# A change to a kernel

A Trainium2 kernel in raw Bass. Each change is traced through the code before it is run; then its result is given, and at the end why.

## The inputs

The reference program's inputs, by name, type and shape:

~~~text
x: float32 [128, 32, 512]
itok_B_0_15: int32 [128]
itok_B_3_7: int32 [128]
L0_cond_weights: float32 [16, 32, 32]
L0_ffn_W_base: float32 [512, 512]
L0_ffn_b_base: float32 [512]
L0_ffn_W_gate: float32 [8, 512]
L0_ffn_A: float32 [8, 16, 512]
L0_ffn_B: float32 [8, 512, 16]
L1_cond_A: float32 [8, 512, 16]
L1_cond_B: float32 [8, 16, 512]
L1_ffn_gate_w: float32 [16, 512]
L1_ffn_bias: float32 [16]
L1_ffn_Wg: float32 [16, 256, 512]
L1_ffn_Wu: float32 [16, 256, 512]
L1_ffn_Wd: float32 [16, 512, 256]
L1_ffn_Sg: float32 [256, 512]
L1_ffn_Su: float32 [256, 512]
L1_ffn_Sd: float32 [512, 256]
~~~

## The kernel

This version passes the check below. Parts that the changes do not touch are left out, as marked.

~~~python
from contextlib import ExitStack
import concourse.bass as bass
from concourse import mybir
F32 = mybir.dt.float32
F32R = mybir.dt.float32r
I32 = mybir.dt.int32
U32 = mybir.dt.uint32
ALU = mybir.AluOpType
ACT = mybir.ActivationFunctionType
AX = mybir.AxisListType
P = 128
BATCH, SEQ, D = 128, 32, 512
TOK = BATCH * SEQ
NT = TOK // P
BPT = P // SEQ
KC = D // P
E0, K0, R = 8, 2, 16
E1, K1, I1 = 16, 4, 256
IC = I1 // P
NE = E1 + 1
NA = 8
GU = 2 * I1
REGION = TOK + P
SPARE = E1
NS = TOK * K1 // P + SPARE
ROWS = E1 * REGION + SPARE * P
U = 4
V = 8
ROW = R + 4
A_COL, W_COL, T_COL = R, R + 1, R + 2
AHEAD = 5
def adaln_ffn_kernel(nc, x, cond, adapters, batch_adapters, cond_w, base_w, base_b, gate_lora0, lora_b0, adapter_b,
                     adapter_a, gate1, bias1, gate_up, down, out):
    q_rows = nc.dram_tensor("q_rows", [ROWS, ROW], F32).ap()
    t_rows = nc.dram_tensor("t_rows", [TOK, ROW], F32).ap()
    acc = nc.dram_tensor("acc", [TOK + (1 + U) * P, D], F32).ap()
    xr = x.rearrange("b s d -> (b s) d")
    outr = out.rearrange("b s d -> (b s) d")
    with ExitStack() as ctx:
        def sb(name, shape, dt=F32):
            return ctx.enter_context(nc.sbuf_tensor(name, shape, dt))
        def sem(name):
            return ctx.enter_context(nc.semaphore(name))
        bank = [ctx.enter_context(nc.psum_tensor(f"bank{i}", [P, 512], F32)) for i in range(8)]
# ... lines 45 to 54 left out
        row_t = sb("row_t", [P, V, ROW])
# ... lines 56 to 60 left out
        def sb1(name, shape, dt=F32):
            return first_use.enter_context(nc.sbuf_tensor(name, shape, dt))
        wd_raw = sb1("wd_raw", [P, NE * IC, D])
        stage = [sb1(f"stage{b}", [P, KC, GU])[:, :, :] for b in range(2)]
        with nc.sbuf_tensor("base_w_hi", [P, KC, D], F32R) as base_w_hi:
# ... lines 66 to 76 left out
        cond_row = sb1("cond_row", [P, NT], U32)
# ... lines 78 to 81 left out
        base_w_lo = sb1("base_w_lo", [P, KC, D], F32R)
# ... lines 83 to 100 left out
        yT_hi = sb1("yT_hi", [P, 2, KC, P], F32R)
        yT_lo = sb1("yT_lo", [P, 2, KC, P], F32R)
        hw = sb1("hw", [P, E0, R])
        hwT_hi = sb1("hwT_hi", [P, P], F32R)
        hwT_lo = sb1("hwT_lo", [P, P], F32R)
# ... lines 106 to 113 left out
        exp0 = sb1("exp0", [P, K0])
# ... lines 115 to 118 left out
        exp1 = sb1("exp1", [P, E1])
# ... lines 120 to 126 left out
        mask = sb1("mask", [P, 2, E1], F32R)
        rk = sb1("rk", [P, E1])
        rowno = sb1("rowno", [P, E1])
        iota_s = sb1("iota_s", [1, NS])
        ge = sb1("ge", [1, NS, E1])
        ts = yT[0:1, :, :, :].rearrange("p s c t -> p (s c t)")[:, 0:4 * NS].rearrange("p (a n) -> p a n", a=4)
        first_use.close()
        wd_lo = sb("wd_lo", [P, NE * IC, D], F32R)
        tok_i = sb("tok_i", [P, U], U32)
        qxT = sb("qxT", [P, 2, P])
        sg = sb("sg", [P, 2, I1])
        z = sb("z", [P, 2, I1])
        z_hi = sb("z_hi", [P, 2, IC, P], F32R)
        z_lo = sb("z_lo", [P, 2, IC, P], F32R)
        y_sb = sb("y_sb", [P, U, D])
        m_tile = sb("m_tile", [P, 2, GU])
        behind = 3 * KC * GU - U - 2 * (P + 2 * I1 + 2 * IC * P + GU) - U * D
        sb("behind", [P, behind])
        wd_hi = sb("wd_hi", [P, NE * IC, D], F32R)
        sums = m_all[:, 0:V, :]
        s = {n: sem(n) for n in (
            "made", "consts", "cond_in", "small_in", "cond_row", "gl0_in", "base_w_in", "lb0_in", "ab_in", "aa_in",
            "split_hi", "split_lo", "gate_q_mm", "gate_q_ready", "ci_ready", "bd_ready", "xb_ready",
            "hwT_hi", "yT_mm", "yT_ready", "yT_hi", "yT_lo", "h_mm", "d_ready", "exp0", "r0_step", "hw_ready", "hwT_mm",
            "hwT_lo", "base_mm", "r_mm", "x1_ready", "x1T_mm", "x1T_ready", "q_mm", "qT_ready", "s_mm", "exp1", "r1_step", "w_ready", "mask_ready", "rank_mm", "rank_step",
            "rank_done", "row_step", "rows_ready", "wd_in", "zeros_out",
            "m_mm", "m_ready", "t_step", "pad_ready", "tables", "pads", "spare_out", "wd_hi", "wd_lo",
            "qx_ready", "qx_mm", "qxT_ready", "gu_mm", "silu", "z_ready", "z_hi", "z_lo", "m_tile",
            "y_mm", "y_ready", "tok_ready", "out_ready",
            "dve_held", "pool_held")}
        def ring(name, n):
            return [sem(f"{name}{i}") for i in range(n)]
        x_in, w_in, x1_out, scat, t_out = (ring(n, U) for n in ("x_in", "w_in", "x1_out", "scat", "t_out"))
        st_in = ring("st_in", 3)
        row_in = ring("row_in", V)
        added = ring("added", U)
        a_in = ring("a_in", V)
        o_out = ring("o_out", V)
        Y, X1T, HT, H, R0, R1, Q, QT = bank
        RB = (R0, R1)
        FB = (H, R0, R1)
        EARLY = {NT - 4: 0, NT - 3: 1, NT - 1: 2, NT: 3, NT + 1: 4, NT + 2: 5, NT + 3: 6}
        rank_ps = HT[:, P:P + 2 * E1]
        s_ps, q_ps = QT[:, 0:E1], QT[:, E1:E1 + R]
        b_qx, b_gu, b_y = Y, (X1T, HT), (Q, QT, R0, R1)
        def back(u, p, lag, n):
            d = p - lag
            return u + d // n, d % n
        def live(u, p, n, count):
            return not isinstance(u, int) or 0 <= n * u + p < count
        def late(u, p, n, k):
            return not isinstance(u, int) or n * u + p >= k
        def adds(u, p):
            return 16 * (V // U * u + p // U) + 16
        def passes(eng, n, count, lag, lead, body, most_lead=None, after_lead=None, start=None):
            first = -(-(lag + n) // n)
            last = (count - (lead if most_lead is None else most_lead)) // n
            for i in range(-lead if start is None else start, first * n):
                body(i // n, i % n)
                if i == 0 and after_lead:
                    after_lead()
            with eng.Fori(first, last) as u:
                for p in range(n):
                    body(u, p)
            for i in range(last * n, count + lag):
                body(i // n, i % n)
        def stage_of(e):
            if e < 4:
                return e % 2, 16 * (e // 2) + 16
            b = (e + 1) % 3
            return b, 16 * ((e + 1) // 3) + (0 if b == 2 else 16)
        block = ctx.enter_context(nc.Block())
        @block.sync
        def _(sp):
            def step(u, p):
                t = U * u + p
                if live(u, p, U, NT):
                    if late(u, p, U, U):
                        sp.wait_ge(s["x1_ready"], t - U + 1)
                    sp.dma_start(xt[:, p, :], xr[bass.ts(t, P), :]).then_inc(x_in[p], 16)
                    if isinstance(u, int) and t == 0:
                        sp.dma_start(gl0_sb[:, :, :], gate_lora0).then_inc(s["gl0_in"], 16)
                        sp.wait_ge(s["cond_in"], 16 * BPT)
                        sp.dma_start(stage[1], base_w).then_inc(s["base_w_in"], 16)
                    if isinstance(u, int) and t == 1:
                        sp.dma_start(lb0_sb[:, :], lora_b0).then_inc(s["lb0_in"], 16)
                        sp.dma_start(ab_sb[:, :, :], adapter_b).then_inc(s["ab_in"], 16)
                        sp.dma_start(aa_sb[:, :, :], adapter_a).then_inc(s["aa_in"], 16)
                        sp.dma_start(g1_sb[:, :, :], gate1).then_inc(s["aa_in"], 16)
                        sp.wait_ge(s["made"], 7)
                        sp.dma_start(acc[TOK:TOK + P, :], zero_tile[:, :]).then_inc(s["zeros_out"], 16)
                        sp.wait_ge(s["consts"], 5)
                        for n in range(SPARE):
                            sp.dma_start(q_rows[E1 * REGION + n * P:E1 * REGION + (n + 1) * P, :],
                                         pad_row[:, 1 + n % U, :]).then_inc(s["spare_out"], 16)
                    if isinstance(u, int) and t == U - 1:
                        sp.wait_ge(s["split_lo"], 1)
                        sp.wait_ge(s["split_hi"], 1)
                        for b in range(2):
                            sp.dma_start(stage[b], gate_up[b]).then_inc(st_in[b], 16)
                v, w = back(u, p, 2, U)
                if live(v, w, U, NT):
                    sp.dma_start(wd_raw[:, bass.ds(U * v + w, 1), :], down[:, bass.ds(U * v + w, 1), :])\
                        .then_inc(s["wd_in"], 16)
                v, w = back(u, p, 6, U)
                if live(v, w, U, NT):
                    sp.wait_ge(s["x1_ready"], U * v + w + 1)
                    sp.dma_start(acc[bass.ts(U * v + w, P), :], x1[:, w, :]).then_inc(x1_out[w], 16)
                    sp.wait_ge(s["w_ready"], U * v + w + 1)
                    sp.dma_start(t_rows[bass.ts(U * v + w, P), :], rows[:, w, 0, :]).then_inc(t_out[w], 16)
            passes(sp, U, NT, 6, 0, step)
            for n in range(NT, NE * IC):
                sp.dma_start(wd_raw[:, n, :], down[:, n, :]).then_inc(s["wd_in"], 16)
            with sp.Fori(4, (NE + 1) // 3) as u:
                for b in range(3):
                    sp.wait_ge(s["m_mm"], 3 * u + b - 3)
                    sp.dma_start(stage[b], gate_up[3 * u + b - 1]).then_inc(st_in[b], 16)
            sp.wait_ge(s["tables"], 3)
            sp.wait_ge(s["pads"], 16 * E1)
# ... lines 246 to 249 left out
            def free_row(t, u, p, n):
                if late(u, p, V, V) or n:
                    sp.wait_ge(s["qx_ready"], t - V + 1)
                    sp.wait_ge(s["tok_ready"], t - V + 1)
            def tile_step(u, p):
                t = V * u + p
                free_row(t, u, p, 0)
                row = sp.value_load(tile_row[0:1, bass.ds(t, 1)], min_val=0, max_val=ROWS - P)
                sp.dma_start(row_t[:, p, :], q_rows[bass.ds(row, P), :]).then_inc(row_in[p], 16)
            passes(sp, V, NS, 0, 0, tile_step)
            def load_shared(u, p):
                t = V * u + p
                sp.wait_ge(s["qx_ready"], NS + t - V + 1)
                if isinstance(u, int) and t < V:
                    sp.wait_ge(s["tok_ready"], NS + t - V + 1)
                sp.dma_start(row_t[:, p, :], t_rows[bass.ts(t, P), :]).then_inc(row_in[p], 16)
            def load_sums(u, p):
                sp.dma_start(sums[:, p, :], acc[bass.ts(V * u + p, P), :]).then_inc(a_in[p], 16)
            def store_out(u, p):
                t = V * u + p
                sp.wait_ge(s["out_ready"], t + 1)
                sp.dma_start(outr[bass.ts(t, P), :], sums[:, p, :]).then_inc(o_out[p], 16)
# ... lines 272 to 276 left out
            def last_step(u, p):
                v, w = back(u, p, 1 - V, V)
                if live(v, w, V, NT) and late(u, p, V, 1):
                    load_shared(v, w)
                v, w = back(u, p, -AHEAD, V)
                if live(v, w, V, NT):
                    if late(v, w, V, V):
                        sp.wait_ge(o_out[w], 16 * v)
                    load_sums(v, w)
                v, w = back(u, p, 1, V)
                if live(v, w, V, NT):
                    store_out(v, w)
# ... lines 289 to 292 left out
        def _(pool):
            def fill(dst, **how):
                return pool.iota(dst, allow_small_or_imprecise_dtypes=True, **how)
# ... lines 296 to 300 left out
            pool.memset(zero_tile[:, :], 0.0).then_inc(s["made"], 1)
# ... lines 302 to 316 left out
            def gather_cond(u, p):
                if late(u, p, U, U):
                    pool.wait_ge(s["bd_ready"], U * u + p - U + 1)
                pool.tensor_copy(cidx[:, p:p + 1], cond_row[:, bass.ds(U * u + p, 1)]).then_inc(s["ci_ready"], 1)
                pool.wait_ge(s["ci_ready"], U * u + p + 1)
                pool.sem_inc(s["pool_held"])
                pool.indirect_dma_start(
                    out=wrow[:, p, :], out_offset=None, in_=cond_w,
                    in_offset=bass.IndirectOffsetOnAxis(ap=cidx[:, p:p + 1], axis=0)).then_inc(w_in[p], 16)
# ... lines 326 to 367 left out
            def add_step(u, p):
# ... lines 369 to 371 left out
                for d in range(1, U):
                    v, w = back(u, p, d, V)
                    if late(u, p, V, d):
                        pool.wait_ge(added[w % U], adds(v, w) + new)
                pool.wait_ge(s["tok_ready"], t + 1)
                pool.wait_ge(s["y_ready"], t + 1)
                pool.sem_inc(s["pool_held"])
# ... lines 379 to 383 left out
        def _(act):
            for b in range(BPT):
                act.dma_start(cond_i[b * SEQ:(b + 1) * SEQ, :], cond[b:b + 1, :].broadcast_to([SEQ, NT]))\
                    .then_inc(s["cond_in"], 16)
            act.wait_ge(s["cond_in"], 16 * BPT)
            for b in range(BPT):
                act.dma_start(adapter_i[b * SEQ:(b + 1) * SEQ, :], adapters[b:b + 1, :].broadcast_to([SEQ, NT]))\
                    .then_inc(s["small_in"], 16)
            act.dma_start(base_b_sb[:, :], base_b.rearrange("(a d) -> a d", a=1).broadcast_to([P, D]))\
                .then_inc(s["small_in"], 16)
            act.dma_start(bias_sb[:, :], bias1.rearrange("(a d) -> a d", a=1).broadcast_to([P, E1]))\
                .then_inc(s["small_in"], 16)
            act.dma_start(batch_i[:, :], batch_adapters.rearrange("(a d) -> a d", a=1).broadcast_to([P, BATCH]))\
                .then_inc(s["small_in"], 16)
            act.wait_ge(s["base_w_in"], 16)
            act.copy(base_w_hi[:, :, :], stage[1]).then_inc(s["split_hi"], 1)
            def load_stage(e):
                b = stage_of(e)[0]
                act.dma_start(stage[b], gate_up[e]).then_inc(st_in[b], 16)
            def fold(e):
                act.wait_ge(s["m_mm"], e + 1)
                act.copy(m_all[:, e, :], (H if e < 3 else FB[e % 3])[:, :]).then_inc(s["m_ready"], 1)
            def step(u, p):
                i = U * u + p if isinstance(u, int) else None
                if i == NT:
                    act.wait_ge(s["base_mm"], NT)
                    load_stage(4)
                if i is not None and i > NT:
# ... lines 412 to 414 left out
                if live(v, w, U, NT):
                    t = U * v + w
                    act.wait_ge(s["hwT_mm"], t + 1)
                    if late(v, w, U, 1):
                        act.wait_ge(s["r_mm"], t)
                    act.copy(hwT_hi[:, :], HT[:, 0:P]).then_inc(s["hwT_hi"], 1)
                if live(u, p, U, NT):
                    act.wait_ge(s["d_ready"], U * u + p + 1)
                    act.activation(exp0[:, :], d0[:, :], ACT.Exp, accum_out=sum0[:, 0:1]).then_inc(s["exp0"], 1)
                v, w = back(u, p, -1, U)
                if live(v, w, U, NT):
                    t = U * v + w
                    act.wait_ge(s["yT_mm"], t + 1)
                    if late(v, w, U, 2):
                        act.wait_ge(s["base_mm"], t - 1)
                    act.copy(yT[:, w % 2, :, :].rearrange("p c t -> p (c t)"), Y[:, :]).then_inc(s["yT_ready"], 1)
                    act.copy(yT_hi[:, w % 2, :, :].rearrange("p c t -> p (c t)"), Y[:, :]).then_inc(s["yT_hi"], 1)
                v, w = back(u, p, 2, U)
                if live(v, w, U, NT):
                    t = U * v + w
                    act.wait_ge(s["x1T_mm"], t + 1)
                    if late(v, w, U, 1):
                        act.wait_ge(s["q_mm"], t)
                    act.copy(x1T[:, :, :].rearrange("p c t -> p (c t)"), X1T[:, :]).then_inc(s["x1T_ready"], 1)
                if i in EARLY and i < NT:
                    fold(EARLY[i])
                    load_stage((2, 3, 5)[EARLY[i]])
                v, w = back(u, p, 3, U)
                if live(v, w, U, NT):
                    t = U * v + w
                    act.wait_ge(s["s_mm"], t + 1)
                    if late(v, w, U, 1):
                        act.wait_ge(s["mask_ready"], t)
                    act.activation(exp1[:, :], s_ps, ACT.Exp, scale=-1.0).then_inc(s["exp1"], 1)
                    if late(v, w, U, U):
                        act.wait_ge(scat[w], 16 * K1 * v)
# ... lines 451 to 456 left out
            def first_gate():
                act.wait_ge(s["gate_q_mm"], 1)
                act.copy(gate_q[:, 0:E1], Q[:, 0:E1]).then_inc(s["gate_q_ready"], 1)
            passes(act, U, NT, 3, 1, step, after_lead=first_gate)
            def high(e):
                act.copy(wd_hi[:, bass.ds(2 * e, 2), :], wd_raw[:, bass.ds(2 * e, 2), :]).then_inc(s["wd_hi"], 1)
            for e in (5, 6, 7):
                fold(e)
                load_stage(e + 3)
            act.wait_ge(s["wd_in"], 16 * NE * IC)
            act.wait_ge(s["pad_ready"], 1)
            act.wait_ge(s["t_step"], 12)
            act.wait_ge(s["zeros_out"], 16)
            for p in range(U):
                act.wait_ge(added[p], 16)
            act.wait_ge(s["row_step"], NT)
            act.wait_ge(s["rows_ready"], NT)
            for p in range(U):
                act.wait_ge(scat[p], 16 * K1 * (NT // U))
                act.wait_ge(x1_out[p], 16 * (NT // U))
                act.wait_ge(t_out[p], 16 * (NT // U))
            for e in range(8, NE):
                fold(e)
                if e == 11:
                    act.wait_ge(s["tables"], 3)
                for n in range(3 * (e - 8), min(3 * (e - 8) + 3, NE)):
                    high(n)
            def silu(t, i, p):
                act.wait_ge(s["gu_mm"], t + 1)
                if i is None or i >= 2:
                    act.wait_ge(s["z_ready"], t - 1)
                act.activation(sg[:, p % 2, :], b_gu[p % 2][:, 0:I1], ACT.Silu).then_inc(s["silu"], 1)
            def z_high(t, i, p):
                act.wait_ge(s["z_ready"], t + 1)
                if i is None or i >= 2:
                    act.wait_ge(s["y_mm"], t - 1)
                act.copy(z_hi[:, p % 2, :, :].rearrange("p c t -> p (c t)"), z[:, p % 2, :]).then_inc(s["z_hi"], 1)
            def turned(t, i, p):
                act.wait_ge(s["qx_mm"], t + 1)
                if i is None or i >= 2:
                    act.wait_ge(s["gu_mm"], t - 1)
                act.copy(qxT[:, p % 2, :], b_qx[:, 0:P]).then_inc(s["qxT_ready"], 1)
            def index(u, p):
                return V * u + p if isinstance(u, int) else None
            def tile_step(u, p):
                t = V * u + p
                if live(u, p, V, NS):
                    silu(t, index(u, p), p)
                v, w = back(u, p, 1, V)
                if live(v, w, V, NS):
                    z_high(V * v + w, index(v, w), w)
                v, w = back(u, p, -1, V)
                if live(v, w, V, NS):
                    turned(V * v + w, index(v, w), w)
                v, w = back(u, p, 2, V)
                if live(v, w, V, NS):
                    act.wait_ge(s["y_mm"], V * v + w + 1)
                    if late(v, w, V, U):
                        act.wait_ge(added[w % U], adds(v, w))
                    act.activation(y_sb[:, w % U, :], b_y[w % U][:, :], ACT.Copy, scale=row_t[:, w, W_COL:W_COL + 1])\
                        .then_inc(s["y_ready"], 1)
            def last_step(u, p):
                t = NS + V * u + p
                if live(u, p, V, NT):
                    silu(t, None, p)
                v, w = back(u, p, 1, V)
                if live(v, w, V, NT):
                    z_high(NS + V * v + w, None, w)
                v, w = back(u, p, -1, V)
                if live(v, w, V, NT):
                    turned(NS + V * v + w, None, w)
            def step(u, p):
                tile_step(u, p)
                i = V * u + p - NS if isinstance(u, int) else -V
                if i >= -1:
                    last_step(i // V, i % V)
# ... lines 533 to 535 left out
        def _(pe):
            def mm(o, lhsT, rhs, start, stop):
                return pe.matmul(o, lhsT, rhs, start=start, stop=stop)
            def mm_split(o, left, right, start, stop):
                mm(o, left[0], right[0], start, False)
                mm(o, left[1], right[0], False, False)
                return mm(o, left[0], right[1], False, stop)
            def fold(e, bank, b, loaded):
                pe.wait_ge(st_in[b], loaded)
                for c in range(KC):
                    last = mm(bank[:, :], aa_sb[:, c, :], stage[b][:, c, :], c == 0, c == KC - 1)
                last.then_inc(s["m_mm"], 1)
            def step(u, p):
# ... lines 549 to 559 left out
                if live(u, p, U, NT):
# ... lines 561 to 566 left out
                    if i is not None and i - 1 in EARLY:
                        pe.wait_ge(s["m_ready"], EARLY[i - 1] + 1)
                    for c in range(KC):
                        last = mm(H[:, 0:E0 + E0 * R], yT[:, p % 2, c, :], gl0_sb[:, c, :], c == 0, c == KC - 1)
                    last.then_inc(s["h_mm"], 1)
                v, w = back(u, p, -1, U)
                if live(v, w, U, NT):
# ... lines 574 to 576 left out
                    if late(v, w, U, 1):
                        pe.wait_ge(s["yT_lo"], t)
                    for c in range(KC):
                        last = mm(Y[:, c * P:(c + 1) * P], xt[:, w, c * P:(c + 1) * P],
                                  bd[:, w % 2, :, :].rearrange("p b d -> p (b d)"), True, True)
                    last.then_inc(s["yT_mm"], 1)
                v, w = back(u, p, 1, U)
                if live(v, w, U, NT):
                    t = U * v + w
                    pe.wait_ge(s["hw_ready"], t + 1)
                    if late(v, w, U, 1):
                        pe.wait_ge(s["hwT_lo"], t)
                    if late(v, w, U, 4):
                        pe.wait_ge(s["rank_done"], t - 3)
                    pe.transpose(HT[:, 0:P], hw[:, :, :].rearrange("p e r -> p (e r)"), ident[:, :])\
                        .then_inc(s["hwT_mm"], 1)
                v, w = back(u, p, 2, U)
                if live(v, w, U, NT):
                    t = U * v + w
                    pe.wait_ge(s["x1_ready"], t + 1)
                    if late(v, w, U, 1):
                        pe.wait_ge(s["x1T_ready"], t)
                    for c in range(KC):
                        last = pe.transpose(X1T[:, c * P:(c + 1) * P], x1[:, w, c * P:(c + 1) * P], ident[:, :])
                    last.then_inc(s["x1T_mm"], 1)
                if live(u, p, U, NT):
                    t = U * u + p
                    pe.wait_ge(s["yT_lo"], t + 1)
                    if isinstance(u, int) and t == 0:
                        pe.wait_ge(s["split_hi"], 1)
                        pe.wait_ge(s["split_lo"], 1)
                    if late(u, p, U, 2):
                        pe.wait_ge(s["x1_ready"], t - 1)
                    for c in range(KC):
                        last = mm_split(RB[p % 2][:, :], (yT_hi[:, p % 2, c, :], yT_lo[:, p % 2, c, :]),
                                        (base_w_hi[:, c, :], base_w_lo[:, c, :]), c == 0, False)
                    last.then_inc(s["base_mm"], 1)
                    if i in EARLY:
                        pe.wait_ge(s["hw_ready"], t + 1)
                        fold(EARLY[i], H, *stage_of(EARLY[i]))
                v, w = back(u, p, 4, U)
                if live(v, w, U, NT):
                    t = U * v + w
                    pe.wait_ge(s["mask_ready"], t + 1)
                    pe.wait_ge(s["hwT_lo"], min(t + 4, NT) if isinstance(u, int) else t + 4)
                    mm(rank_ps[:, 0:E1], tri_r[:, :], mask[:, w % 2, :], True, True)
                    mm(rank_ps[:, E1:2 * E1], ones_r[:, :], mask[:, w % 2, :], True, True).then_inc(s["rank_mm"], 1)
                v, w = back(u, p, 3, U)
                if live(v, w, U, NT):
                    t = U * v + w
                    pe.wait_ge(s["qT_ready"], t + 1)
                    if late(v, w, U, 1):
                        pe.wait_ge(s["exp1"], t)
                        pe.wait_ge(s["row_step"], t)
                    mm(QT[:, 0:E1 + R], qT[:, w % 2, :], gate_q[:, :], True, True).then_inc(s["s_mm"], 1)
                v, w = back(u, p, 2, U)
                if live(v, w, U, NT):
                    t = U * v + w
                    pe.wait_ge(s["x1T_ready"], t + 1)
                    if isinstance(u, int) and t == 0:
                        pe.wait_ge(s["ab_in"], 16)
                        pe.wait_ge(s["gate_q_ready"], 2)
                    if late(v, w, U, 1):
                        pe.wait_ge(s["qT_ready"], t)
                    for c in range(KC):
                        last = mm(Q[:, 0:P], ab_sb[:, c, :], x1T[:, c, :], c == 0, c == KC - 1)
                    last.then_inc(s["q_mm"], 1)
                v, w = back(u, p, 1, U)
                if live(v, w, U, NT):
                    t = U * v + w
                    pe.wait_ge(s["hwT_lo"], t + 1)
                    if isinstance(u, int) and t == 0:
                        pe.wait_ge(s["split_lo"], 2)
                    mm_split(RB[w % 2][:, :], (hwT_hi[:, :], hwT_lo[:, :]), (lb0_hi[:, :], lb0_lo[:, :]),
                             False, True).then_inc(s["r_mm"], 1)
            def first_gate():
                pe.wait_ge(s["aa_in"], 32)
                for c in range(KC):
                    last = mm(Q[:, 0:E1], aa_sb[:, c, :], g1_sb[:, c, :], c == 0, c == KC - 1)
                last.then_inc(s["gate_q_mm"], 1)
            pe.wait_ge(s["consts"], 9)
            passes(pe, U, NT, 4, 1, step, after_lead=first_gate)
            pe.wait_ge(s["m_ready"], 5)
            fold(7, FB[1], *stage_of(7))
            with pe.Fori(3, (NE + 1) // 3) as u:
                for b in range(3):
                    pe.wait_ge(s["m_ready"], 3 * u - 3 + b)
                    fold(3 * u - 1 + b, FB[(b + 2) % 3], b, 16 * u + (0 if b == 2 else 16))
            pe.wait_ge(s["tables"], 3)
            pe.wait_ge(s["rank_done"], NT)
            pe.wait_ge(s["exp1"], NT)
            def part(tensor, e, c, n):
                if isinstance(e, int):
                    return tensor[:, n * e + c, :]
                return tensor[:, bass.ds(e * n + c, 1), :].rearrange("p a n -> p (a n)")
            def gate_up_product(t, i, p, weights):
                pe.wait_ge(s["qxT_ready"], t + 1)
                if i is None or i >= 2:
                    pe.wait_ge(s["z_ready"], t - 1)
                for c in range(2 * IC):
                    cols = slice(c * P, (c + 1) * P)
                    last = mm(b_gu[p % 2][:, cols], weights[:, cols], qxT[:, p % 2, :], True, True)
                last.then_inc(s["gu_mm"], 1)
            def turn_q(t, i, p):
                pe.wait_ge(s["qx_ready"], t + 1)
                if i is None or i >= 1:
                    pe.wait_ge(s["qxT_ready"], t)
                pe.transpose(b_qx[:, 0:P], qx[:, p % 2, :, :].rearrange("p a r -> p (a r)"), ident[:, :])\
                    .then_inc(s["qx_mm"], 1)
            def down_product(t, p, e, free):
                pe.wait_ge(s["z_lo"], t + 1)
                free()
                for c in range(IC):
                    last = mm_split(b_y[p % U][:, :], (z_hi[:, p % 2, c, :], z_lo[:, p % 2, c, :]),
                                    (part(wd_hi, e, c, IC), part(wd_lo, e, c, IC)), c == 0, c == IC - 1)
                last.then_inc(s["y_mm"], 1)
            def expert_of(t):
                return pe.value_load(tile_e[0:1, bass.ds(t, 1)], min_val=0, max_val=NE - 1)
            def index(u, p):
                return V * u + p if isinstance(u, int) else None
            def tile_step(u, p):
                v, w = back(u, p, 2, V)
                if live(v, w, V, NS):
                    e = expert_of(V * v + w)
                if live(u, p, V, NS):
                    pe.wait_ge(s["m_tile"], V * u + p + 1)
                    gate_up_product(V * u + p, index(u, p), p, m_tile[:, p % 2, :])
                v, w = back(u, p, -1, V)
                if live(v, w, V, NS):
                    turn_q(V * v + w, index(v, w), w)
                v, w = back(u, p, 2, V)
                if live(v, w, V, NS):
                    t = V * v + w
                    def free():
                        if late(v, w, V, U):
                            pe.wait_ge(s["y_ready"], t - U + 1)
                        elif w == 0:
                            pe.wait_ge(s["m_ready"], NE)
                            pe.wait_ge(s["wd_hi"], NE)
                            pe.wait_ge(s["wd_lo"], NE)
                    down_product(t, w, e, free)
            def last_step(u, p):
# ... lines 719 to 726 left out
                    def free():
                        if late(v, w, V, U):
                            pe.wait_ge(s["out_ready"], t - U + 1)
                        else:
                            pe.wait_ge(s["y_ready"], NS + t - U + 1)
                    down_product(NS + t, w, NE - 1, free)
            def step(u, p):
                tile_step(u, p)
                i = V * u + p - NS if isinstance(u, int) else -V
                if i >= -1:
                    last_step(i // V, i % V)
# ... lines 738 to 740 left out
        def _(dve):
            def low(out_, exact, high, what):
                dve.tensor_tensor(out_, exact, high.bitcast(F32), ALU.subtract).then_inc(s[what], 1)
            dve.wait_ge(s["made"], 4)
            dve.tensor_scalar(c_i[:, :], part_i[:, :], SEQ - 1, None, ALU.bitwise_and).then_inc(s["t_step"], 1)
            dve.tensor_scalar(own_i[:, :], part_i[:, :], R.bit_length() - 1, None, ALU.arith_shift_right)\
# ... lines 747 to 749 left out
            dve.tensor_copy(own[:, :], own_i[:, :]).then_inc(s["t_step"], 1)
            dve.tensor_copy(part_f[:, :], part_i[:, :]).then_inc(s["t_step"], 1)
            dve.wait_ge(s["cond_in"], 16 * BPT)
            dve.wait_ge(s["t_step"], 5)
            dve.tensor_scalar(cond_row[:, :], cond_i[:, :], float(SEQ), c_f[:, 0:1], ALU.mult, ALU.add)\
                .then_inc(s["cond_row"], 1)
            dve.wait_ge(s["consts"], 5)
            dve.tensor_reduce(gate_q[:, E1:E1 + R], ident[:, :].rearrange("p (a r) -> p r a", a=NA), AX.X, ALU.add)\
                .then_inc(s["gate_q_ready"], 1)
            dve.wait_ge(s["split_hi"], 1)
            low(base_w_lo[:, :, :], stage[1], base_w_hi[:, :, :], "split_lo")
            dve.wait_ge(s["consts"], 9)
            dve.tensor_copy(rowno[:, :], region_f[:, :]).then_inc(s["t_step"], 1)
            dve.tensor_copy(tri_r[:, :], tri[:, :]).then_inc(s["t_step"], 1)
            dve.tensor_copy(ones_r[:, :], ones[:, :]).then_inc(s["t_step"], 1)
            dve.wait_ge(s["t_step"], 8)
            def later_inputs():
                dve.wait_ge(s["lb0_in"], 16)
                dve.tensor_copy(lb0_hi[:, :], lb0_sb[:, :]).then_inc(s["t_step"], 1)
                dve.wait_ge(s["small_in"], 16 * (BPT + 3))
                dve.tensor_copy(head[:, :, A_COL - R], adapter_i[:, :]).then_inc(s["t_step"], 1)
                dve.tensor_copy(batch_a[:, :], batch_i[:, :]).then_inc(s["t_step"], 1)
                dve.wait_ge(s["t_step"], 11)
                low(lb0_lo[:, :], lb0_sb[:, :], lb0_hi[:, :], "split_lo")
            def routing(zero, one, rank):
# ... lines 775 to 778 left out
                if live_rank:
                    dve.wait_ge(s["rank_mm"], t2 + 1)
                    dve.tensor_tensor(rk[:, :], rank_ps[:, 0:E1], rowno[:, :], ALU.add).then_inc(s["rank_step"], 1)
                if live1:
                    dve.wait_ge(s["exp1"], t1 + 1)
                    dve.tensor_scalar(score[:, 0, :], exp1[:, :], 1.0, None, ALU.add).then_inc(s["r1_step"], 1)
                if live_rank:
                    dve.wait_ge(s["rank_step"], at2 + 1)
                    dve.tensor_tensor(rowno[:, :], rowno[:, :], rank_ps[:, E1:2 * E1], ALU.add)\
                        .then_inc(s["rank_done"], 1)
                    dve.tensor_tensor(ohr[:, :, :], oh[:, :, :],
                                      rk[:, :].rearrange("p (a e) -> p a e", a=1).broadcast_to([P, K1, E1]),
                                      ALU.mult).then_inc(s["rank_step"], 1)
                if live1:
                    dve.wait_ge(s["r1_step"], at1 + 1)
                    dve.reciprocal(score[:, 1, :], score[:, 0, :]).then_inc(s["r1_step"], 1)
                if live0:
                    dve.wait_ge(s["h_mm"], t0 + 1)
                    dve.sem_inc(s["dve_held"])
                    dve.max(top0[:, :], H[:, 0:E0]).then_inc(s["r0_step"], 1)
                if live_rank:
                    dve.wait_ge(s["rank_step"], at2 + 2)
                    dve.tensor_reduce(slot_f[:, :], ohr[:, :, :], AX.X, ALU.add).then_inc(s["rank_step"], 1)
# ... lines 802 to 821 left out
                    dve.tensor_copy(slot_i[:, p2, :], slot_f[:, :]).then_inc(s["rank_step"], 1)
# ... lines 823 to 832 left out
                    dve.tensor_reduce(sum1[:, 0:1], top1[:, 0:K1], AX.X, ALU.add).then_inc(s["r1_step"], 1)
# ... lines 834 to 848 left out
                    dve.tensor_scalar(sum1[:, 1:2], sum1[:, 0:1], 1e-20, None, ALU.add).then_inc(s["r1_step"], 1)
# ... lines 850 to 853 left out
                if live1:
                    dve.wait_ge(s["r1_step"], at1 + 8)
                    with nc.allow_low_precision(reason="sums of a few 0s and at most one 1 are exact"):
                        dve.tensor_reduce(mask[:, p1 % 2, :], oh[:, :, :].rearrange("p k e -> p e k"), AX.X,
                                          ALU.add).then_inc(s["mask_ready"], 1)
                    dve.reciprocal(sum1[:, 2:3], sum1[:, 1:2]).then_inc(s["r1_step"], 1)
                if live0:
                    if late(u0, p0, U, 1):
                        dve.wait_ge(s["hwT_mm"], t0)
                    dve.wait_ge(s["r0_step"], at0 + 6)
                    dve.scalar_tensor_tensor(
                        out=hw[:, :, :], in0=H[:, E0:E0 + E0 * R].rearrange("p (e r) -> p e r", e=E0),
                        scalar=sum0[:, 1:2],
                        in1=w0[:, :].rearrange("p (e a) -> p e a", a=1).broadcast_to([P, E0, R]),
                        op0=ALU.mult, op1=ALU.mult).then_inc(s["hw_ready"], 1)
                if live1:
                    dve.wait_ge(s["rows_ready"], t1 + 1)
                    dve.wait_ge(s["r1_step"], at1 + 9)
                    dve.tensor_scalar(rows[:, p1, :, W_COL], top1[:, 0:K1], sum1[:, 2:3], None, ALU.mult)\
                        .then_inc(s["w_ready"], 1)
            def step(u, p):
                v, w = back(u, p, 2, U)
                if live(v, w, U, NT):
                    dve.wait_ge(s["xb_ready"], U * v + w + 1)
                    dve.wait_ge(s["r_mm"], U * v + w + 1)
                    if late(v, w, U, U):
                        dve.wait_ge(x1_out[w], 16 * v)
                    dve.tensor_tensor(x1[:, w, :], RB[w % 2][:, :], xt[:, w, :], ALU.add)\
                        .then_inc(s["x1_ready"], 1)
                routing((u, p), back(u, p, 4, U), back(u, p, 5, U))
                v, w = back(u, p, 1, U)
                if live(v, w, U, NT):
                    dve.wait_ge(s["hwT_hi"], U * v + w + 1)
                    if late(v, w, U, 1):
                        dve.wait_ge(s["r_mm"], U * v + w)
                    low(hwT_lo[:, :], HT[:, 0:P], hwT_hi[:, :], "hwT_lo")
                    dve.wait_ge(s["yT_mm"], U * v + w + 1)
                    dve.tensor_tensor(xt[:, w, :], xt[:, w, :], base_b_sb[:, :], ALU.add).then_inc(s["xb_ready"], 1)
                v, w = back(u, p, -1, U)
                if live(v, w, U, NT):
                    dve.wait_ge(s["yT_hi"], U * v + w + 1)
                    low(yT_lo[:, w % 2, :, :].rearrange("p c t -> p (c t)"), Y[:, :],
                        yT_hi[:, w % 2, :, :].rearrange("p c t -> p (c t)"), "yT_lo")
                v, w = back(u, p, 2, U)
                if live(v, w, U, NT):
                    t = U * v + w
                    dve.wait_ge(s["q_mm"], t + 1)
                    if late(v, w, U, 2):
                        dve.wait_ge(s["s_mm"], t - 1)
                    dve.scalar_tensor_tensor(
                        out=qT[:, w % 2, :].rearrange("p (b d) -> p b d", b=BPT),
                        in0=batch_a[:, bass.ds(BPT * t, BPT)].rearrange("p (b a) -> p b a", a=1)
                        .broadcast_to([P, BPT, SEQ]),
                        scalar=own[:, :], in1=Q[:, 0:P].rearrange("p (b d) -> p b d", b=BPT),
                        op0=ALU.is_equal, op1=ALU.mult).then_inc(s["qT_ready"], 1)
            passes(dve, U, NT, 5, 1, step, after_lead=later_inputs)
            n = [11]
            def link(ins):
                ins.then_inc(s["t_step"], 1)
                n[0] += 1
                dve.wait_ge(s["t_step"], n[0])
# ... lines 915 to 948 left out
            def index(u, p):
                return V * u + p if isinstance(u, int) else None
            def product_z(t, i, p):
                dve.wait_ge(s["silu"], t + 1)
                if i is None or i >= 2:
                    dve.wait_ge(s["z_lo"], t - 1)
                dve.tensor_tensor(z[:, p % 2, :], sg[:, p % 2, :], b_gu[p % 2][:, I1:GU], ALU.mult)\
                    .then_inc(s["z_ready"], 1)
            def z_low(t, i, p):
                dve.wait_ge(s["z_hi"], t + 1)
                if i is None or i >= 2:
                    dve.wait_ge(s["y_mm"], t - 1)
                low(z_lo[:, p % 2, :, :].rearrange("p c t -> p (c t)"), z[:, p % 2, :],
                    z_hi[:, p % 2, :, :].rearrange("p c t -> p (c t)"), "z_lo")
            def spread(u, p, base):
                t = base + V * u + p
                dve.wait_ge(row_in[p], 16 * (base // V + u) + 16)
                if base or late(u, p, V, 2):
                    dve.wait_ge(s["qx_mm"], t - 1)
                dve.scalar_tensor_tensor(
                    out=qx[:, p % 2, :, :], in0=iota_a[:, :, :], scalar=row_t[:, p, A_COL:A_COL + 1],
                    in1=row_t[:, p:p + 1, 0:R].broadcast_to([P, NA, R]), op0=ALU.is_equal, op1=ALU.mult)\
                    .then_inc(s["qx_ready"], 1)
            def fetch_weights(u, p, e):
                t = V * u + p
                if late(u, p, V, 2):
                    dve.wait_ge(s["gu_mm"], t - 1)
                else:
                    dve.wait_ge(s["m_ready"], NE)
                dve.tensor_copy(m_tile[:, p % 2, :], m_all[:, bass.ds(e, 1), :].rearrange("p a n -> p (a n)"))\
                    .then_inc(s["m_tile"], 1)
            def tile_step(u, p):
                v, w = back(u, p, -2, V)
                if live(v, w, V, NS):
                    e = dve.value_load(tile_e[0:1, bass.ds(V * v + w, 1)], min_val=0, max_val=NE - 1)
                v, w = back(u, p, 3, V)
                if live(v, w, V, NS):
                    if late(v, w, V, U):
                        dve.wait_ge(added[w % U], adds(v, w))
                    dve.wait_ge(s["y_ready"], V * v + w + 1)
                    dve.tensor_copy(tok_i[:, w % U:w % U + 1], row_t[:, w, T_COL:T_COL + 1]).then_inc(s["tok_ready"], 1)
                if live(u, p, V, NS):
                    product_z(V * u + p, index(u, p), p)
                v, w = back(u, p, 1, V)
                if live(v, w, V, NS):
                    z_low(V * v + w, index(v, w), w)
                v, w = back(u, p, -2, V)
                if live(v, w, V, NS):
                    spread(v, w, 0)
                    fetch_weights(v, w, e)
# ... lines 999 to 1014 left out
            def step(u, p):
                tile_step(u, p)
                i = V * u + p - NS if isinstance(u, int) else -V
                if i >= -2:
                    last_step(i // V, i % V)
            passes(dve, V, NS, 3, 2, step)
            passes(dve, V, NT, U, 2, last_step, start=3)
def kernel(x, itok_B_0_15, itok_B_3_7, L0_cond_weights, L0_ffn_W_base, L0_ffn_b_base, L0_ffn_W_gate, L0_ffn_A,
# ... lines 1023 to 1027 left out
    def arr(a):
        return np.asarray(a)
    def chunks(wt):
        return wt.reshape(KC, P, -1).transpose(1, 0, 2)
# ... lines 1032 to 1055 left out
    args = [nc.dram_tensor(n, a.shape, mybir.dt.from_np(a.dtype), kind="ExternalInput").ap()
            for n, a in arrays.items()]
    args.append(nc.dram_tensor("out_0", (BATCH, SEQ, D), F32, kind="ExternalOutput").ap())
# ... lines 1059 to 1062 left out
~~~

## The check

Each version is built for the chip and then run in the instruction-level simulator with its race detector on. The run must end, and the outputs must be finite and agree with the reference within bounds. A version can fail by a data race, a semaphore race, a deadlock, NaN or inf, wrong values, a read of memory that it has not written, or a refusal by the build. The simulator fills memory that was never written with NaN and refuses most reads of bytes that still belong to an earlier tile. The race detector takes semaphore waits and drains, with what follows from them, as order. Queue order serves between TensorE's matmuls and transposes, except in the row-tile case below; on another engine it does not order a compute instruction's write after an earlier compute instruction's read, whatever the distance. It also counts as data races, when nothing orders them, two engines on one PSUM bank and 32-partition quadrant, reads included; two matmuls from different row tiles of one tiling mode into one bank and quadrant; and two Pool instructions in which different Q7 cores both read or both write the same 16 partitions, the cores being counted from each operand's start partition. A wait on an engine's compute instruction covers its earlier compute instructions. Most reads of SBUF or PSUM bytes last written under another tensor's name are refused, padding included.

## Change 1, to the kernel above

~~~diff
--- before.py
+++ after.py
@@ -145,10 +145,12 @@
         wd_hi = sb("wd_hi", [P, NE * IC, D], F32R)
         sums = m_all[:, 0:V, :]
         s = {n: sem(n) for n in (
-            "made", "consts", "cond_in", "small_in", "cond_row", "gl0_in", "base_w_in", "lb0_in", "ab_in", "aa_in",
+            "made", "consts", "cond_in", "small_in", "cond_row", "gl0_in", "lb0_in", "ab_in", "aa_in",
             "split_hi", "split_lo", "gate_q_mm", "gate_q_ready", "ci_ready", "bd_ready", "xb_ready",
-            "hwT_hi", "yT_mm", "yT_ready", "yT_hi", "yT_lo", "h_mm", "d_ready", "exp0", "r0_step", "hw_ready", "hwT_mm",
-            "hwT_lo", "base_mm", "r_mm", "x1_ready", "x1T_mm", "x1T_ready", "q_mm", "qT_ready", "s_mm", "exp1", "r1_step", "w_ready", "mask_ready", "rank_mm", "rank_step",
+            "hwT_hi", "yT_mm", "yT_ready", "yT_hi", "yT_lo", "h_mm", "d_ready", "exp0", "r0_step",
+            "hw_ready", "hwT_mm",
+            "hwT_lo", "base_mm", "r_mm", "x1_ready", "x1T_mm", "x1T_ready", "q_mm", "qT_ready", "s_mm", "exp1",
+            "r1_step", "w_ready", "mask_ready", "rank_mm", "rank_step",
             "rank_done", "row_step", "rows_ready", "wd_in", "zeros_out",
             "m_mm", "m_ready", "t_step", "pad_ready", "tables", "pads", "spare_out", "wd_hi", "wd_lo",
             "qx_ready", "qx_mm", "qxT_ready", "gu_mm", "silu", "z_ready", "z_hi", "z_lo", "m_tile",
@@ -158,6 +160,7 @@
             return [sem(f"{name}{i}") for i in range(n)]
         x_in, w_in, x1_out, scat, t_out = (ring(n, U) for n in ("x_in", "w_in", "x1_out", "scat", "t_out"))
         st_in = ring("st_in", 3)
+        base_w_in = ring("base_w_in", 2)
         row_in = ring("row_in", V)
         added = ring("added", U)
         a_in = ring("a_in", V)
@@ -207,7 +210,9 @@
                     if isinstance(u, int) and t == 0:
                         sp.dma_start(gl0_sb[:, :, :], gate_lora0).then_inc(s["gl0_in"], 16)
                         sp.wait_ge(s["cond_in"], 16 * BPT)
-                        sp.dma_start(stage[1], base_w).then_inc(s["base_w_in"], 16)
+                        for n in range(2):
+                            half = slice(n * KC // 2, (n + 1) * KC // 2)
+                            sp.dma_start(stage[1][:, half, :], base_w[:, half, :]).then_inc(base_w_in[n], 16)
                     if isinstance(u, int) and t == 1:
                         sp.dma_start(lb0_sb[:, :], lora_b0).then_inc(s["lb0_in"], 16)
                         sp.dma_start(ab_sb[:, :, :], adapter_b).then_inc(s["ab_in"], 16)
@@ -220,8 +225,8 @@
                             sp.dma_start(q_rows[E1 * REGION + n * P:E1 * REGION + (n + 1) * P, :],
                                          pad_row[:, 1 + n % U, :]).then_inc(s["spare_out"], 16)
                     if isinstance(u, int) and t == U - 1:
-                        sp.wait_ge(s["split_lo"], 1)
-                        sp.wait_ge(s["split_hi"], 1)
+                        sp.wait_ge(s["split_lo"], 2)
+                        sp.wait_ge(s["split_hi"], 2)
                         for b in range(2):
                             sp.dma_start(stage[b], gate_up[b]).then_inc(st_in[b], 16)
                 v, w = back(u, p, 2, U)
@@ -395,8 +400,6 @@
                 .then_inc(s["small_in"], 16)
             act.dma_start(batch_i[:, :], batch_adapters.rearrange("(a d) -> a d", a=1).broadcast_to([P, BATCH]))\
                 .then_inc(s["small_in"], 16)
-            act.wait_ge(s["base_w_in"], 16)
-            act.copy(base_w_hi[:, :, :], stage[1]).then_inc(s["split_hi"], 1)
             def load_stage(e):
                 b = stage_of(e)[0]
                 act.dma_start(stage[b], gate_up[e]).then_inc(st_in[b], 16)
@@ -429,6 +432,11 @@
                         act.wait_ge(s["base_mm"], t - 1)
                     act.copy(yT[:, w % 2, :, :].rearrange("p c t -> p (c t)"), Y[:, :]).then_inc(s["yT_ready"], 1)
                     act.copy(yT_hi[:, w % 2, :, :].rearrange("p c t -> p (c t)"), Y[:, :]).then_inc(s["yT_hi"], 1)
+                if i == -1:
+                    for n in range(2):
+                        half = slice(n * KC // 2, (n + 1) * KC // 2)
+                        act.wait_ge(base_w_in[n], 16)
+                        act.copy(base_w_hi[:, half, :], stage[1][:, half, :]).then_inc(s["split_hi"], 1)
                 v, w = back(u, p, 2, U)
                 if live(v, w, U, NT):
                     t = U * v + w
@@ -475,7 +483,7 @@
                 act.wait_ge(scat[p], 16 * K1 * (NT // U))
                 act.wait_ge(x1_out[p], 16 * (NT // U))
                 act.wait_ge(t_out[p], 16 * (NT // U))
-            for e in range(8, NE):
+            for e in range(8, E1):
                 fold(e)
                 if e == 11:
                     act.wait_ge(s["tables"], 3)
@@ -508,6 +516,8 @@
                 v, w = back(u, p, -1, V)
                 if live(v, w, V, NS):
                     turned(V * v + w, index(v, w), w)
+                if isinstance(u, int) and V * u + p == 0:
+                    fold(E1)
                 v, w = back(u, p, 2, V)
                 if live(v, w, V, NS):
                     act.wait_ge(s["y_mm"], V * v + w + 1)
@@ -603,8 +613,8 @@
                     t = U * u + p
                     pe.wait_ge(s["yT_lo"], t + 1)
                     if isinstance(u, int) and t == 0:
-                        pe.wait_ge(s["split_hi"], 1)
-                        pe.wait_ge(s["split_lo"], 1)
+                        pe.wait_ge(s["split_hi"], 2)
+                        pe.wait_ge(s["split_lo"], 2)
                     if late(u, p, U, 2):
                         pe.wait_ge(s["x1_ready"], t - 1)
                     for c in range(KC):
@@ -646,7 +656,7 @@
                     t = U * v + w
                     pe.wait_ge(s["hwT_lo"], t + 1)
                     if isinstance(u, int) and t == 0:
-                        pe.wait_ge(s["split_lo"], 2)
+                        pe.wait_ge(s["split_lo"], 3)
                     mm_split(RB[w % 2][:, :], (hwT_hi[:, :], hwT_lo[:, :]), (lb0_hi[:, :], lb0_lo[:, :]),
                              False, True).then_inc(s["r_mm"], 1)
             def first_gate():
@@ -658,10 +668,13 @@
             passes(pe, U, NT, 4, 1, step, after_lead=first_gate)
             pe.wait_ge(s["m_ready"], 5)
             fold(7, FB[1], *stage_of(7))
-            with pe.Fori(3, (NE + 1) // 3) as u:
+            with pe.Fori(3, NE // 3) as u:
                 for b in range(3):
                     pe.wait_ge(s["m_ready"], 3 * u - 3 + b)
                     fold(3 * u - 1 + b, FB[(b + 2) % 3], b, 16 * u + (0 if b == 2 else 16))
+            for e in range(NE // 3 * 3 - 1, E1):
+                pe.wait_ge(s["m_ready"], e - 2)
+                fold(e, FB[e % 3], *stage_of(e))
             pe.wait_ge(s["tables"], 3)
             pe.wait_ge(s["rank_done"], NT)
             pe.wait_ge(s["exp1"], NT)
@@ -704,6 +717,9 @@
                 v, w = back(u, p, -1, V)
                 if live(v, w, V, NS):
                     turn_q(V * v + w, index(v, w), w)
+                if isinstance(u, int) and V * u + p == 0:
+                    pe.wait_ge(s["m_ready"], E1 - 2)
+                    fold(E1, FB[E1 % 3], *stage_of(E1))
                 v, w = back(u, p, 2, V)
                 if live(v, w, V, NS):
                     t = V * v + w
@@ -756,8 +772,6 @@
             dve.wait_ge(s["consts"], 5)
             dve.tensor_reduce(gate_q[:, E1:E1 + R], ident[:, :].rearrange("p (a r) -> p r a", a=NA), AX.X, ALU.add)\
                 .then_inc(s["gate_q_ready"], 1)
-            dve.wait_ge(s["split_hi"], 1)
-            low(base_w_lo[:, :, :], stage[1], base_w_hi[:, :, :], "split_lo")
             dve.wait_ge(s["consts"], 9)
             dve.tensor_copy(rowno[:, :], region_f[:, :]).then_inc(s["t_step"], 1)
             dve.tensor_copy(tri_r[:, :], tri[:, :]).then_inc(s["t_step"], 1)
@@ -894,6 +908,11 @@
                     dve.wait_ge(s["yT_hi"], U * v + w + 1)
                     low(yT_lo[:, w % 2, :, :].rearrange("p c t -> p (c t)"), Y[:, :],
                         yT_hi[:, w % 2, :, :].rearrange("p c t -> p (c t)"), "yT_lo")
+                if isinstance(u, int) and U * u + p == -1:
+                    for n in range(2):
+                        half = slice(n * KC // 2, (n + 1) * KC // 2)
+                        dve.wait_ge(s["split_hi"], n + 1)
+                        low(base_w_lo[:, half, :], stage[1][:, half, :], base_w_hi[:, half, :], "split_lo")
                 v, w = back(u, p, 2, U)
                 if live(v, w, U, NT):
                     t = U * v + w
@@ -974,6 +993,8 @@
                 if late(u, p, V, 2):
                     dve.wait_ge(s["gu_mm"], t - 1)
                 else:
+                    dve.wait_ge(s["m_ready"], E1)
+                if isinstance(u, int) and t == 2:
                     dve.wait_ge(s["m_ready"], NE)
                 dve.tensor_copy(m_tile[:, p % 2, :], m_all[:, bass.ds(e, 1), :].rearrange("p a n -> p (a n)"))\
                     .then_inc(s["m_tile"], 1)
@@ -986,7 +1007,8 @@
                     if late(v, w, V, U):
                         dve.wait_ge(added[w % U], adds(v, w))
                     dve.wait_ge(s["y_ready"], V * v + w + 1)
-                    dve.tensor_copy(tok_i[:, w % U:w % U + 1], row_t[:, w, T_COL:T_COL + 1]).then_inc(s["tok_ready"], 1)
+                    dve.tensor_copy(tok_i[:, w % U:w % U + 1], row_t[:, w, T_COL:T_COL + 1])\
+                        .then_inc(s["tok_ready"], 1)
                 if live(u, p, V, NS):
                     product_z(V * u + p, index(u, p), p)
                 v, w = back(u, p, 1, V)
~~~

### Trace

**Step 1. The hunks in order.**
- Semaphore list: `base_w_in` leaves the dictionary. The other lines are only rewrapped.
- `base_w_in = ring("base_w_in", 2)`: two semaphores.
- SP, t = 0: `base_w` is loaded into `stage[1]` as two halves of KC.
- SP, t = 3: waits `split_lo` and `split_hi` at 2.
- ACT: the copy to `base_w_hi` moves from the prologue to step i = -1, in halves.
- ACT fold loop: `range(8, E1)`. `fold(E1)` moves into tile step 0, after `turned`.
- PE: `split_*` thresholds become 2, 2 and 3.
- PE: the Fori ends at `NE // 3`, then come static folds. `fold(E1, FB[E1 % 3], ...)` moves into tile step 0.
- DVE: `low(base_w_lo...)` moves to step -1, in halves.
- DVE `fetch_weights`: t = 0 and 1 wait `m_ready` at E1, and t = 2 adds a wait at NE.
- The `tok_i` copy is rewrapped.

**Step 2. Base weight halves.** With KC = 4, the slices are 0:2 and 2:4. Each DMA has its own semaphore at 16, so no shared count can be filled by the wrong DMA. ACT copies half n after `base_w_in[n]`, and `split_hi` reaches 1 and then 2. DVE waits `split_hi` n+1 and subtracts that half. `split_lo` counts 1 and 2, and `later_inputs` runs after DVE step 0 and makes it 3. PE waits for 2 before the base product and for 3 before the `lb0` product. SP overwrites `stage[1]` only after both reach 2. All counts agree.

**Step 3. Can the start deadlock?** `passes` calls `body(-1, 3)`, so i = -4 + 3 = -1 on both engines. ACT first copies Y for tile 0, which needs `x_in[0]`, issued before the halves. SP issues the halves after `cond_in`, which the ACT prologue feeds. At t = 3 SP waits for work that needs only tile 0. The printed waits close no cycle. The routing lines left out are not judged.

**Step 4. PE fold counts.** NE = 17. `Fori(3, 5)` gives u = 3, 4, hence e = 8 to 13. The static range is `range(14, 16)`, so e = 14, 15. `stage_of(14)` is (0, 96): loads 0, 2, 5, 8, 11, 14 make six, or 96. `stage_of(16)` is (2, 80): loads 4, 7, 10, 13, 16 make five, or 80. The waits `e - 2` are 12 and 13, which cover folds 11 and 12 on the same banks. For e = 16, `m_ready` at 14 covers fold 13. These hold.

**Step 5. PSUM of the late fold.** `FB[16 % 3]` is R0, also `b_y[2]`. The first `down_product`, t = 0 at PE step 2, waits `m_ready` at NE, so `b_y[2]` is written only after ACT has read R0. The gate-up products use X1T and HT, and `b_qx` uses Y. No bank clash appears.

**Step 6. Does the late fold deadlock?** PE step 0 runs gate-up 0, turn 1, then fold 16. Gate-up 0 needs `m_tile` 1, which now needs `m_ready` 16, and ACT reaches that with folds 0 to 15. Turn 1 needs `qx_ready` 2, made in DVE's lead. ACT step 0 runs silu 0 and turned 1, then fold 16. DVE waits for 17 only at t = 2, in its step 0 after `product_z(0)`, which waits silu 0. No cycle. The wd_hi work is complete by e = 13, since range(15, 17) is its last part.

**Step 7. Which bytes does fold 16 read?** It reads `stage[2]`. In the passing code all folds ended before `m_tile` was written, by the wait at NE. Does anything written in tiles 0 and 1 lie over the third stage? `wd_lo` takes the place of `wd_raw`, both NE * IC * D, and `stage0`, `stage1` and `base_w_hi` follow `wd_raw`. The declaration of `stage[2]` is left out. The printed `behind = 3 * KC * GU - ...` sizes the region after `wd_lo` as three stages, 6144 floats, and `load_stage(4)`, the first load of `stage[2]`, waits `base_mm` NT, when `base_w_hi` is finished. Both put the third stage at floats 4096 to 6143.

**Step 8. Offsets in that region, in floats.**
- `tok_i`: 0 to 3.
- `qxT`: 8 to 263.
- `sg`: 264 to 775.
- `z`: 776 to 1287.
- `z_hi`: 1288 to 1799.
- `z_lo`: 1800 to 2311.
- `y_sb`: 2312 to 4359.
- `m_tile`: 4360 to 5383.
- `behind`: 764 floats, up to 6147.

Buffers through `z_lo` lie over stages 0 and 1, whose last folds are 14 and 15. `y_sb` is written after `y_mm`, hence after `m_ready` 17. Both slots of `m_tile` lie wholly inside `stage[2]`.

**Step 9. Is the write of `m_tile` ordered with the last use of `stage[2]`?** SP issues `gate_up[16]` into `stage[2]` after `m_mm` 14. DVE at t = 0 and 1 now waits `m_ready` at 16, which covers folds 0 to 15 and says nothing of `st_in[2]` at 80. The only printed wait for 80 is in PE's fold 16. The row loads come later on SP's queue, and it is doubtful whether `row_in` stands for the earlier DMA: the Trainium skill's DMA page says completion is not FIFO per issuing engine. So DVE's copies into `m_tile` slots 0 and 1 may be unordered with the DMA write of the same bytes.

**Step 10. The PE side.** PE's gate-up 0 waits `m_tile` 1 and then fold 16 reads `stage[2]`, so slot 0 is already written over the staged weights. Slot 1, written in DVE step -1, has no order with fold 16's read: `m_tile` at 2 is awaited only at PE step 1. The added wait at t = 2 comes after both writes. On any schedule the shared expert's folded weights are damaged, or the read meets bytes under another name.

**Step 11. `m_all`.** ACT writes `m_all[:, 16, :]` while DVE reads index e for tiles 0 and 1. Whether e can be 16 there rests on `tile_e`, whose lines are left out. It is not needed for the verdict.

**Step 12. Forecast.** The split base load holds. The lowered wait in `fetch_weights` does not: `m_tile` lies over the third stage while fold 16, and perhaps the DMA of `gate_up[16]`, still uses it. The unordered DVE and DMA writes are met first, as a data race. The foreign-name read and wrong values would follow. The remaining doubts are the unseen declaration of `stage[2]` and what `row_in` stands for.

Verdict before the run: it fails with a data race (chance of passing: 6 in 100).

### Result

The version read memory that it had not written, or went out of bounds.

~~~text
RuntimeError: Attempt to read data for sbuf tensor stage2 (id: 25) accessed memory that's potentially conflicting with
  - m_tile (line 41, 
~~~

## Trying a fix

Step 10 found this: PE's late fold 16 reads `stage2` after DVE has written `m_tile` over it; the message, cut after "line 41,", names both tensors. `m_tile` needs bytes free by `m_ready` 16. Exchanging it with `y_sb` keeps the late fold and the early copies.

~~~diff
--- before.py
+++ after.py
@@ -139,6 +139,6 @@
         z_hi = sb("z_hi", [P, 2, IC, P], F32R)
         z_lo = sb("z_lo", [P, 2, IC, P], F32R)
+        m_tile = sb("m_tile", [P, 2, GU])
         y_sb = sb("y_sb", [P, U, D])
-        m_tile = sb("m_tile", [P, 2, GU])
         behind = 3 * KC * GU - U - 2 * (P + 2 * I1 + 2 * IC * P + GU) - U * D
         sb("behind", [P, behind])
~~~

`m_tile` moves to floats 2312 to 3335, inside `stage[1]`, whose last reader, fold 15, is covered by `m_ready` at 16. `y_sb` moves to 3336 to 5383 and is first written after `y_mm`, hence after `m_ready` at NE. The total and `behind` stay the same. The risk left is `m_all`: index 16 in tile 0 or 1 would race, though early tiles likely name low experts. Chance of passing: 88 in 100.

The patched version passed the check.

The run confirms that the exchange cures the fault; the patched version was not run on a chip. It adds no wait and gives up no overlap: fold 16 stays late and the copies for tiles 0 and 1 stay early. That those tiles do not name expert 16 is still a guess at the lines that fill `tile_e`; the pass bears it out only for the inputs of the check. The try said that index 16 in tile 0 would race. That copy is ordered before ACT's write of `m_all[:, 16, :]`, through PE's wait on `m_tile` at 1 and then fold 16, so it would read bytes that fold 16 has not yet filled; only tile 1's copy would race.

## Why change 1 failed

The deciding rule comes from the check: most reads of bytes last written under another tensor's name are refused. In the kernel before the change, the wait of `fetch_weights` at NE put every fold before the first write of `m_tile`, so the shared bytes were safe.

By the code, a chip can be harmed too: fold 16 may multiply overwritten weights. Not run.

The trace in hindsight. Steps 7 to 10 reached the cause. Step 12 went wrong: "The unordered DVE and DMA writes are met first, as a data race." It assumed that the pair is unordered. Step 10 had already found the stronger fact: PE's wait on `m_tile` 1 precedes its fold 16, so the write of slot 0 is ordered before the read, and the read is refused. The race in step 9 does not exist: DVE waits for `row_in[0]` at 16 before its first copy into `m_tile`, and that later load on SP's queue uses the same 16 engines, each of which increments only after its earlier writes, so the DMA of `gate_up[16]` has landed. The message does not report it.

Step 10 also said that "on any schedule" the folded weights are damaged or the read meets a foreign name. That holds: `row_in[0]` at 16 shows that the DMA has landed before the write of slot 0, so fold 16 always meets overwritten bytes.

Step 11 is wrong for tile 0: ACT does not write `m_all[:, 16, :]` while DVE reads for that tile, since PE waits for `m_tile` at 1 before fold 16, and ACT's write waits for fold 16.

The patched version has neither the refused read nor the unordered write of slot 1. `m_tile` now lies over stage 1, whose DMA PE awaited before fold 15, and `y_sb` is written after fold 16.

To carry over. When the last read of a buffer is deferred past a lowered wait, compute which later tensors lie over that buffer and check each first write against the deferred read. If the overwrite is ordered before the read, the buffer's load is ordered before the overwrite, and the read is among the most that the check refuses under another tensor's name, forecast the refused read.
